# Period and share of the chunks that go through the TensorE binning path in the GNN edge loop

A Trainium2 kernel in raw Bass, reviewed for correctness before it was run.

## The reference

~~~python
import numpy as np
import jax
import jax.numpy as jnp
def _softmax(x, axis=-1):
    return jax.nn.softmax(x, axis=axis)
def _gelu(x):
    return jax.nn.gelu(x, approximate=True)
def _silu(x):
    return jax.nn.silu(x)
def _sigmoid(x):
    return jax.nn.sigmoid(x)
def _layernorm(x, axis=-1, eps=1e-05):
    m = jnp.mean(x, axis=axis, keepdims=True)
    v = jnp.var(x, axis=axis, keepdims=True)
    return (x - m) / jnp.sqrt(v + eps)
def _scatter_add(tgt, idx, src, axis=0):
    return tgt.at[idx].add(src)
def _segment_sum(src, seg, n):
    return jax.ops.segment_sum(src, seg, n)
kernel_name = 'mk_gnn_preln_d1_gnn_r8_ca77dd'
def setup_inputs(seed: int=0):
    np.random.seed(seed)
    _w = jnp.asarray
    def _rec_inputs():
        import jax
        import jax.numpy as jnp
        _gk = jax.random.key(seed)
        x = -0.000202 + 1 * jax.random.normal(jax.random.fold_in(_gk, 1), (6250, 128), jnp.float32)
        src = jax.random.randint(jax.random.fold_in(_gk, 2), (200000,), 0, 6250, jnp.int32)
        dst = jnp.minimum((6250 * jax.random.uniform(jax.random.fold_in(_gk, 3), (200000,)) ** 2.0).astype(jnp.int32), 49999)
        _o = jnp.argsort(dst, stable=True)
        src = src[_o]
        dst = dst[_o]
        edge_attr_20 = jax.random.uniform(jax.random.fold_in(_gk, 11), (200000, 20), jnp.float32, 0.0, 1)
        edge_weight1 = jax.random.uniform(jax.random.fold_in(_gk, 13), (200000, 1), jnp.float32, 0.0, 1)
        return (x, src, dst, edge_attr_20, edge_weight1)
    x, src, dst, edge_attr_20, edge_weight1 = _rec_inputs()
    def _L0_gnn_setup():
        import jax, jax.numpy as jnp
        import numpy as np
        N_ATOMS = 6250
        N_PAIRS = 200000
        F = 128
        NF = 128
        RBF = 20
        LOG2 = float(np.log(2.0))
        def shifted_softplus(x):
            return jax.nn.softplus(x) - LOG2
        key = jax.random.key(seed)
        ks = jax.random.split(key, 12)
        inv = lambda n: 1.0 / np.sqrt(n)
        return {'atomic_embedding': jax.random.normal(ks[0], (N_ATOMS, F), jnp.float32), 'pair_indices': jax.random.randint(ks[1], (2, N_PAIRS), 0, N_ATOMS, jnp.int32), 'f_ij': jax.random.uniform(ks[2], (N_PAIRS, RBF), jnp.float32), 'f_ij_cutoff': jax.random.uniform(ks[3], (N_PAIRS, 1), jnp.float32), 'W_in': jax.random.normal(ks[4], (F, NF), jnp.float32) * inv(F), 'W_f1': jax.random.normal(ks[5], (RBF, NF), jnp.float32) * inv(RBF), 'b_f1': jnp.zeros((NF,), jnp.float32), 'W_f2': jax.random.normal(ks[6], (NF, NF), jnp.float32) * inv(NF), 'b_f2': jnp.zeros((NF,), jnp.float32), 'W_o1': jax.random.normal(ks[7], (NF, F), jnp.float32) * inv(NF), 'b_o1': jnp.zeros((F,), jnp.float32), 'W_o2': jax.random.normal(ks[8], (F, F), jnp.float32) * inv(F), 'b_o2': jnp.zeros((F,), jnp.float32)}
    _L0_gnn_all = _L0_gnn_setup()
    _L0_gnn_in = {k: v for k, v in _L0_gnn_all.items() if k in ('W_in', 'W_f1', 'b_f1', 'W_f2', 'b_f2', 'W_o1', 'b_o1', 'W_o2', 'b_o2')}
    del _L0_gnn_all
    return {'x': x, 'src': src, 'dst': dst, 'edge_attr_20': edge_attr_20, 'edge_weight1': edge_weight1, 'L0_gnn_W_in': _L0_gnn_in['W_in'], 'L0_gnn_W_f1': _L0_gnn_in['W_f1'], 'L0_gnn_b_f1': _L0_gnn_in['b_f1'], 'L0_gnn_W_f2': _L0_gnn_in['W_f2'], 'L0_gnn_b_f2': _L0_gnn_in['b_f2'], 'L0_gnn_W_o1': _L0_gnn_in['W_o1'], 'L0_gnn_b_o1': _L0_gnn_in['b_o1'], 'L0_gnn_W_o2': _L0_gnn_in['W_o2'], 'L0_gnn_b_o2': _L0_gnn_in['b_o2']}
def reference(x, src, dst, edge_attr_20, edge_weight1, L0_gnn_W_in, L0_gnn_W_f1, L0_gnn_b_f1, L0_gnn_W_f2, L0_gnn_b_f2, L0_gnn_W_o1, L0_gnn_b_o1, L0_gnn_W_o2, L0_gnn_b_o2):
    import jax
    import jax.numpy as jnp
    def _L0_gnn_ref(atomic_embedding, pair_indices, f_ij, f_ij_cutoff, W_in, W_f1, b_f1, W_f2, b_f2, W_o1, b_o1, W_o2, b_o2):
        import jax, jax.numpy as jnp
        import numpy as np
        N_ATOMS = 6250
        N_PAIRS = 200000
        F = 128
        NF = 128
        RBF = 20
        LOG2 = float(np.log(2.0))
        def shifted_softplus(x):
            return jax.nn.softplus(x) - LOG2
        idx_i = pair_indices[0]
        idx_j = pair_indices[1]
        x = atomic_embedding @ W_in
        W_ij = shifted_softplus(f_ij @ W_f1 + b_f1) @ W_f2 + b_f2
        W_ij = W_ij * f_ij_cutoff
        x_ij = x[idx_j] * W_ij
        out = jax.ops.segment_sum(x_ij, idx_i, num_segments=N_ATOMS)
        return shifted_softplus(out @ W_o1 + b_o1) @ W_o2 + b_o2
    edge_index = jnp.stack([src, dst])
    h = jnp.maximum(_layernorm(x, axis=-1), 0.0)
    x = x + _L0_gnn_ref(h, edge_index, edge_attr_20, edge_weight1, L0_gnn_W_in, L0_gnn_W_f1, L0_gnn_b_f1, L0_gnn_W_f2, L0_gnn_b_f2, L0_gnn_W_o1, L0_gnn_b_o1, L0_gnn_W_o2, L0_gnn_b_o2)
    return x
_drawn_inputs = setup_inputs
def setup_inputs(seed=0):
    import zlib
    import numpy as np
    out = dict(_drawn_inputs(seed))
    spreads = {'L0_gnn_b_f1': (0.0, 0.1),
     'L0_gnn_b_f2': (0.0, 0.1),
     'L0_gnn_b_o1': (0.0, 0.1),
     'L0_gnn_b_o2': (0.0, 0.1)}
    factors = {}
    for name, (base, spread) in spreads.items():
        noise = np.random.default_rng([zlib.crc32(name.encode()), seed]).standard_normal(out[name].shape)
        drawn = base * np.exp(spread * noise) if base else spread * noise
        out[name] = jnp.asarray(drawn.astype(out[name].dtype))
    for name, factor in factors.items():
        out[name] = (out[name] * factor).astype(out[name].dtype)
    return out
~~~

## The kernel before

This version passed the check below.

Parts that the change does not touch are left out, as marked.

~~~python
from contextlib import ExitStack
import math
import concourse.bass as bass
from concourse import mybir
P = 128
T = 4
CE = P * T
W = 42
KW = 3 * W
U = 16
ON_PE = (3, 7, 11, 15)
BINS = 16
CAP = 64
FIRST_PEELED = 2
SLOTS = 4
FW = P + 1
def gnn_kernel(nc, x, src, src_cols, dst, dst_cols, attr_cols, cutoff_cols, W_in, W_f1, b_f1, W_f2, b_f2, W_o1, b_o1, W_o2, b_o2, out):
    fp32, bf16, fp16, i32, i16 = (mybir.dt.float32, mybir.dt.bfloat16, mybir.dt.float16, mybir.dt.int32, mybir.dt.int16)
    ALU, ACT, AX = mybir.AluOpType, mybir.ActivationFunctionType, mybir.AxisListType
    N, F = x.shape
    NCH, HALVES, RBF, HALF = attr_cols.shape
    assert HALVES == 2 and HALF == CE // 2 and RBF <= 32 and F == P
    G = -(-NCH // P)
    rows_of = [min(P, NCH - g * P) for g in range(G)]
    NB = -(-N // P)
    NLAST = N - (NB - 1) * P
    NQ = -(-NB // 4)
    EB = 3
    NPC = -(-NB // EB)
    assert NLAST == P or (NB % 4 == 1 and NB % EB == 1)
    ACC_ROWS = -(-(N + P) // (10 * P)) * 10 * P
    LN2 = math.log(2.0)
    NU = NCH // U
    NPE = NU * len(ON_PE)
    NL = NB * P // BINS
    JT = BINS * CAP // P
    PC = 3 * F + 2
    NQU = len(ON_PE)
    assert NU >= FIRST_PEELED + 2 and NL <= 512 and NPE % 4 == 0 and NQU % SLOTS == 0 and JT == 2 * SLOTS and F == P
    acc = [nc.dram_tensor(f"acc{t}", (ACC_ROWS, F), fp32, kind="Internal").ap() for t in range(T)]
    xw_parts = nc.dram_tensor("xw_parts", (3, N, F), fp32, kind="Internal").ap()
    src_rows = nc.dram_tensor("src_rows", (NCH, CE), i16, kind="Internal").ap()
    dst_rows = nc.dram_tensor("dst_rows", (NCH, CE), bf16, kind="Internal").ap()
    ctx = ExitStack()
    with ctx:
        def sb(name, shape, dt=fp32):
            return ctx.enter_context(nc.sbuf_tensor(name, shape, dt))
        def sem(name):
            return ctx.enter_context(nc.semaphore(name))
        def high_half(words):
            return words.bitcast(bf16).rearrange("p (n two) -> p n two", two=2)[:, :, 1]
        ident = sb("ident", [P, P])
        ones = sb("ones", [P, P])
        ones_bf = sb("ones_bf", [P, P], bf16)
        column_no = sb("column_no", [P, P])
        row_no = sb("row_no", [P, 1])
        is_row = sb("is_row", [P, 3])
        weight = sb("weight", [P, 1])
        weight_limit = sb("weight_limit", [P, 1])
        weight_bits = sb("weight_bits", [P, 1], i32)
        later_bf = sb("later_bf", [P, P], bf16)
        counting = sb("counting", [P, BINS * CAP], fp16)
        spare_row = sb("spare_row", [P, 1])
        w_in = sb("w_in", [P, F])
        w_f1 = sb("w_f1", [64 + RBF, F])
        w_f2 = sb("w_f2", [P, F])
        w_o1 = sb("w_o1", [P, F])
        w_o2 = sb("w_o2", [P, F])
        bf1 = sb("bf1", [P, 1])
        bf1_negative = sb("bf1_negative", [P, 1])
        bf1_less_ln2 = sb("bf1_less_ln2", [P, P])
        bo1 = sb("bo1", [P, 1])
        bo1_negative = sb("bo1_negative", [P, 1])
        bo1_less_ln2 = sb("bo1_less_ln2", [P, P])
        bf2_row = sb("bf2_row", [P, F])
        bo2_row = sb("bo2_row", [P, F])
        bf2_hi = sb("bf2_hi", [P, F], bf16)
        bf2_mid = sb("bf2_mid", [P, F], bf16)
        bf2_rest = sb("bf2_rest", [P, F])
        bf2_sum = sb("bf2_sum", [P, F])
        bf2_parts = sb("bf2_parts", [P, T, F], bf16)
        stats = sb("stats", [P, NB, 6])
        meanvar = sb("meanvar", [P, NB, 2])
        std = sb("std", [P, NB])
        rstd = sb("rstd", [P, NB])
        region1 = sb("region1", [P, max(3 * G * CE, BINS * NL)])
        src_int = region1[:, 0:NCH * T].bitcast(i32).rearrange("p (c t) -> p c t", t=T)
        dst_f = region1[:, G * CE:2 * G * CE].rearrange("p (g e) -> p g e", g=G)
        accT = region1[:, 0:BINS * NL].rearrange("p (b l) -> p b l", b=BINS)
        pe_src, local_i, bit_i = (region1[:, 2 * G * CE + k * NPE * T:2 * G * CE + (k + 1) * NPE * T].bitcast(i32).rearrange("p (n t) -> p n t", t=T) for k in range(3))
        bin_f = region1[:, 2 * G * CE + 3 * NPE * T:2 * G * CE + 4 * NPE * T].rearrange("p (n t) -> p n t", t=T)
        assert 4 * NPE * T <= G * CE
        region2 = sb("region2", [P, max(NB * F, 4 * T * EB * F, 14 * CE + 6 * T)])
        normed = region2[:, 0:NB * F].rearrange("p (b f) -> p b f", f=F)
        hidden_exp, hidden, xg, same = (
            region2[:, k * 2 * CE:(k + 1) * 2 * CE].rearrange("p (h e) -> p h e", h=2) for k in range(4))
        message = region2[:, 14 * CE - 6 * CE:14 * CE - 4 * CE + 2 * T].rearrange("p (h t c) -> p h t c", h=2, t=T)
        summed = region2[:, 10 * CE + 2 * T:14 * CE + 6 * T].rearrange("p (s t c) -> p s t c", s=4, t=T)
        acc_sb = region2[:, 0:4 * T * EB * F].rearrange("p (h t n) -> p h t n", h=4, t=T)
        region3 = sb("region3", [P, max(2 * G * CE, T * BINS * CAP, T * NPE * BINS // 2)])
        chunk_i = region3[:, 0:2 * G * CE].bitcast(i32).rearrange("p (k g e) -> p k g e", k=2, g=G)
        in_bin = region3[:, 0:T * NPE * BINS // 2].bitcast(bf16).rearrange("p (t n b) -> p t n b", t=T, b=BINS)
        place = region3[:, 0:T * BINS * CAP].bitcast(bf16).rearrange("p (h t n) -> p h t n", h=2, t=T)
        hid_o = region3[:, 0:2 * EB * F].rearrange("p (h n) -> p h n", h=2)
        parts = sb("parts", [P, 2, 3, 4, F])
        region4 = sb("region4", [P, max(NB * F, SLOTS * JT * PC // 2, 4 * T * F)])
        xs = region4[:, 0:NB * F].rearrange("p (b f) -> p b f", f=F)
        binned = region4[:, 0:SLOTS * JT * PC // 2].bitcast(bf16).rearrange("p (h j c) -> p h j c", h=SLOTS, j=JT)
        gathered = region4[:, 0:4 * T * F].rearrange("p (s t f) -> p s t f", s=4, t=T)
        region5 = sb("region5", [P, max(G * CE, 2 * T * PC, 2 * EB * F)])
        src_16 = region5[:, 0:G * CE // 2].bitcast(i16).rearrange("p (g e) -> p g e", g=G)
        dst_rel = region5[:, G * CE // 2:G * CE].bitcast(bf16).rearrange("p (g e) -> p g e", g=G)
        payload = region5[:, 0:2 * T * PC].rearrange("p (h t c) -> p h t c", h=2, t=T)
        out_sb = region5[:, 0:2 * EB * F].rearrange("p (h b f) -> p h b f", h=2, b=EB)
        ZB = 10
        assert ACC_ROWS // P % ZB == 0
        NZ = ACC_ROWS // P // ZB
        region6 = sb("region6", [P, max(ZB * F, 4 * EB * F) + G * 2 * P])
        zeros = region6[:, 0:ZB * F]
        diag = region6[:, max(ZB * F, 4 * EB * F):].rearrange("p (g k n) -> p g k n", g=G, k=2)
        total, totalT = (region6[:, k * 2 * EB * F:(k + 1) * 2 * EB * F].rearrange("p (h n) -> p h n", h=2) for k in range(2))
        region7 = sb("region7", [P, max(2 * 4 * P, SLOTS * NL, 2 * EB * F)])
        hT = region7[:, 0:2 * 4 * P].rearrange("p (h n) -> p h n", h=2)
        in_node = region7[:, 0:SLOTS * NL].bitcast(bf16).rearrange("p (q h l) -> p q h l", q=2, h=SLOTS)
        log_o = region7[:, 0:2 * EB * F].rearrange("p (h n) -> p h n", h=2)
        dst_min = sb("dst_min", [P, G])
        dst_max = sb("dst_max", [P, G])
        spread = sb("spread", [P, G])
        src_col = sb("src_col", [P, NCH, T])
        cut_col = sb("cut_col", [P, NCH, T])
        row_in_window = sb("row_in_window", [P, 1])
        past_second = sb("past_second", [P, 1])
        base_row = sb("base_row", [1, G * P], i32)
        widest = sb("widest", [1, 2])
        narrow = sb("narrow", [1, 1])
        in_order = sb("in_order", [1, 1], i32)
        digits = sb("digits", [P, NPE, T, 2])
        rank = sb("rank", [P, T, NPE])
        place_col = sb("place_col", [P, NPE, T])
        rank_max = sb("rank_max", [P, 1])
        attrT = sb("attrT", [64 + RBF, 4, CE // 2])
        dst_b = sb("dst_b", [P, 4, CE], bf16)
        src_b = sb("src_b", [P, 4, CE], i16)
        xwin = sb("xwin", [P, 4, F])
        dst_now = sb("dst_now", [P, 4, T], i32)
        onehot = sb("onehot", [P, 2, CE], bf16)
        moved = sb("moved", [P, 4, T])
        target = sb("target", [P, 4, T], i32)
        ps_all = ctx.enter_context(nc.psum_tensor("ps", [P, 8, 512], fp32))
        ps = [ps_all[:, i, :] for i in range(8)]
        hidden_ps = ps_all[:, 4:6, 0:CE // 2]
        sums_ps = [ps[0][:, t * FW:(t + 1) * FW] for t in range(T - 1)] + [ps[5][:, CE // 2:CE // 2 + FW]]
        binned_ps = ps[1]
        s_xs = [sem(f"x_loaded{k}") for k in range(4)]
        s_w = sem("weights_loaded")
        s_chunks = [sem("src_loaded"), sem("dst_loaded")]
        s_cols = sem("src_columns_loaded")
        s_cut = sem("cutoff_columns_loaded")
        s_iota = sem("iota_done")
        s_const = sem("constants_ready")
        s_zero = sem("zeros_ready")
        s_accz = sem("accumulators_cleared")
        s_var = sem("variance_ready")
        s_std = sem("std_ready")
        s_chain = sem("dve_chain")
        s_norm = sem("normed_ready")
        s_tr = sem("hT_in_psum")
        s_hT = sem("hT_ready")
        s_xw = sem("xw_in_psum")
        s_part = [sem(f"xw_part{k}_ready") for k in range(3)]
        s_parts = [sem("xw_parts_stored_even"), sem("xw_parts_stored_odd")]
        s_shift = sem("bo1_less_ln2_ready")
        s_bias = sem("bias_sums_in_psum")
        s_biasr = sem("bias_rows_ready")
        s_src16 = sem("src_rows_16_ready")
        s_rel = sem("dst_rows_relative_ready")
        s_rows = sem("chunk_rows_stored")
        s_chf = sem("chunk_rows_float_ready")
        s_col = sem("columns_ready")
        s_diag = sem("diagonals_ready")
        s_bps = sem("bases_in_psum")
        s_base = sem("bases_ready")
        s_inbin = sem("bins_ready")
        s_rkps = sem("ranks_in_psum")
        s_rank = sem("ranks_ready")
        s_rmax = sem("rank_maxima_ready")
        s_rmps = sem("rank_maxima_in_psum")
        s_flag = sem("order_flag_ready")
        s_attr = [sem(f"attr_loaded{k}") for k in range(4)]
        s_dstb = [sem(f"dst_rows_loaded{k}") for k in range(4)]
        s_srcb = [sem(f"src_rows_loaded{k}") for k in range(4)]
        s_xwin = [sem(f"window_loaded{k}") for k in range(4)]
        s_dnow = [sem(f"dst_now_loaded{k}") for k in range(4)]
        s_gath = [sem(f"rows_gathered{k}") for k in range(4)]
        s_scat = [sem(f"scattered{t}") for t in range(T)]
        s_last_sum = sem("last_sums_ready")
        s_hp = sem("hidden_in_psum")
        s_size = sem("hidden_size_ready")
        s_exp = sem("hidden_exp_ready")
        s_log = sem("hidden_log_ready")
        s_h = sem("hidden_ready")
        s_oh = sem("onehot_ready")
        s_same = sem("same_ready")
        s_wcol = sem("message_weights_ready")
        s_last = sem("last_x_reloaded")
        s_go = sem("pool_may_go")
        s_sp_go = sem("sync_may_go")
        s_moved = sem("moved_ready")
        s_idx = sem("targets_ready")
        s_xgp = sem("xg_in_psum")
        s_xg = sem("xg_ready")
# ... lines 212 to 252 left out
        def on_pe(u, k):
            return k % U in ON_PE and (not known(u) or 0 <= u * U + k < NU * U)
        def exists(u, k):
            return not known(u) or 0 <= u * U + k < NCH
        def pool_chunk(u, k):
            return exists(u, k) and not on_pe(u, k)
        def pe_until(u, k):
            if known(u):
                return sum(1 for c in range(min(u * U + k + 1, NU * U)) if c % U in ON_PE)
            q, r = divmod(k, U)
            return (u + q) * len(ON_PE) + sum(1 for n in ON_PE if n <= r)
        def pool_until(u, k):
            if known(u):
                return max(0, min(u * U + k + 1, NCH)) - pe_until(u, k)
            q, r = divmod(k, U)
            return (u + q) * (U - len(ON_PE)) + (r + 1 - sum(1 for n in ON_PE if n <= r))
        def wait(eng, semaphore, value):
            if CUR[0] and value <= 0:
# ... lines 271 to 278 left out
        def src_rows_until(u, k):
            if known(u):
                return sum(1 for c in range(k % 4, u * U + k + 1, 4) if c % U not in ON_PE or c >= NU * U)
            q, r = divmod(k, U)
            ours = [n for n in range(k % 4, U, 4) if n not in ON_PE]
            return (u + q) * len(ours) + sum(1 for n in ours if n <= r)
        BINNED_AT = {4: (0,), 5: (1, 2), 6: (3, 4), 7: (5, 6), 8: (7,)}
        NODES_AT = ((5, 0, (3, 2)), (6, 0, (1, 0)), (7, 1, (3, 2)), (8, 1, (1, 0)))
        DENSE_AT = ((7, 0), (9, 1))
        ADDED_AT = ((8, 0), (10, 1))
        LAST_DENSE = NU * U - U + ON_PE[-1] + DENSE_AT[-1][0]
        EXTRA = 2 * (SLOTS - 1)
        def tile_of(kk_slot, i):
            return (2 * kk_slot + i) % JT
        def binnings(u, k):
            jobs = []
            for off in sorted(BINNED_AT, reverse=True):
                if (k - off) % U in ON_PE and on_pe(u, k - off):
                    jobs += [(pe_until(u, k - off) - 1, ON_PE.index((k - off) % U) % SLOTS, i) for i in BINNED_AT[off]]
            return jobs
        def dense_jobs(u, k, table, lag):
            jobs = []
            for off, i, *more in sorted(table, reverse=True):
                if (k - off) % U in ON_PE and on_pe(u, k - off):
                    jobs.append((pe_until(u, k - off) - 1, ON_PE.index((k - off) % U) % SLOTS, i, *more))
            if known(u):
                e = u * U + k - LAST_DENSE - 1 - lag
# ... lines 306 to 353 left out
        CUR = [0]
# ... lines 355 to 664 left out
        def _(dve):
# ... lines 666 to 670 left out
            V = nc.vector
# ... lines 672 to 762 left out
            def bins():
                dve.wait_ge(s_cols, 16)
                dve.wait_ge(s_src16, G)
                dve.wait_ge(s_iota, 3)
                for r, k in enumerate(ON_PE):
                    last = V.tensor_copy(pe_src[:, :, :].rearrange("p (u r) t -> p u r t", r=len(ON_PE))[:, :, r, :],
                                         src_int[:, 0:NU * U, :].rearrange("p (u k) t -> p u k t", k=U)[:, :, k, :])
                link(last)
# ... lines 771 to 838 left out
            def hybrid_work():
                def places(u, n, tiles):
                    kk = pe_until(u, n) - 1
                    h = ON_PE.index(n % U) % 2
                    if tiles[0] == 0:
                        wait(dve, s_binps, (kk - 1) * JT)
# ... lines 845 to 847 left out
                def step(u, k):
# ... lines 849 to 879 left out
                    if exists(u, n):
# ... lines 881 to 884 left out
                        if on_pe(u, n):
                            kk = pe_until(u, n) - 1
                            wait(dve, s_binps, (kk - 1) * JT)
                            V.tensor_tensor(payload[:, ON_PE.index(n % U) % 2, :, 0:F], filtered, gate, ALU.mult).then_inc(s_msg, 1)
                            places(u, n, (0, 1))
                        else:
                            V.tensor_tensor(message[:, n % 2, :, 0:F], filtered, gate, ALU.mult).then_inc(s_msg, 1)
                    n = k - 1
                    if on_pe(u, n):
                        kk = pe_until(u, n) - 1
                        h = ON_PE.index(n % U) % 2
                        whole, middle, low = (payload[:, h, :, i * F:(i + 1) * F] for i in range(3))
                        def top(i):
# ... lines 898 to 995 left out
        def _(pe):
            MM, TR = nc.tensor.matmul, nc.tensor.transpose
# ... lines 998 to 1176 left out
_WEIGHTS = ['L0_gnn_W_in', 'L0_gnn_W_f1', 'L0_gnn_b_f1', 'L0_gnn_W_f2', 'L0_gnn_b_f2', 'L0_gnn_W_o1', 'L0_gnn_b_o1',
            'L0_gnn_W_o2', 'L0_gnn_b_o2']
def kernel(**inputs):
# ... lines 1180 to 1206 left out
    for name, a in laid.items():
        a = _np.ascontiguousarray(a)
        arrays[f"in_{name}_dram"] = a
        args.append(nc.dram_tensor(f"in_{name}_dram", a.shape, _mybir.dt.from_np(a.dtype), kind="ExternalInput").ap())
    shape = arrays["in_x_dram"].shape
    args.append(nc.dram_tensor("out_dram", shape, _mybir.dt.float32, kind="ExternalOutput").ap())
# ... lines 1213 to 1216 left out
~~~

## The change

The edge loop handles 512 edges per chunk. It sends some chunks to a TensorE path that bins rows by `src` and accumulates on chip, and the others to the GpSimd scatter path. The change shortens the unit from 16 chunks to 12 and keeps four TensorE chunks per unit, spaced evenly three apart. TensorE's share rises from a quarter to a third, which takes load off the scatter path. All sizes and counts that change follow from `U` and `ON_PE`.

~~~diff
--- before.py
+++ after.py
@@ -6,10 +6,10 @@
 T = 4
 CE = P * T
 W = 42
 KW = 3 * W
-U = 16
-ON_PE = (3, 7, 11, 15)
+U = 12
+ON_PE = (2, 5, 8, 11)
 BINS = 16
 CAP = 64
 FIRST_PEELED = 2
 SLOTS = 4
~~~

## The check

The check is the build for the chip, then a run in the instruction-level simulator with its race detector on. The run must end, and the outputs must be finite and agree with the reference within bounds. The ways it can end:

A. it passes
B. a data race: two accesses to the same memory (SBUF, PSUM or DRAM) that nothing orders, a PSUM bank conflict among them
C. a semaphore race: a wait that different increments can meet, or an increment or clear that is not ordered with a wait and can change what the wait sees
D. deadlock or hang: instructions wait on each other for ever, whether the build finds the cycle, the simulator stops, or the run times out
E. NaN or inf turns up in an output or on the way
F. wrong values: finite, but they differ from the reference by more than the check allows
G. a read of memory that was never written or still holds another tile's data, or an access out of bounds
H. the build refuses the kernel: no space, an operand or instruction that the hardware rules do not allow, or a check of the builder such as low-precision accumulation
I. the chip stops the program with an error

## The review, before the run

**Sizes.** 200000 edges give `NCH` = 391 and `G` = 4. `NU` goes from 24 to 32 and `NPE` from 96 to 128. `NU * U` stays 384, so the tail of seven chunks and `LAST_DENSE` = 392 do not move.

- `assert 4 * NPE * T <= G * CE` holds exactly, 2048 against 2048. These `region1` slices end at 6144 of 6272 words.
- `in_bin` needs 4·128·16/2 = 4096 words, exactly `region3`.
- `digits`, `rank` and `place_col` grow by 2 KiB per partition in all. The listed tensors come to about 185 KiB, which fits.
- If the ranks are taken a quarter of `NPE` at a time, they need 32·16 = 512 fp32 columns. That is exactly the 2 KiB bank given in the Trainium skill's "PSUM — Partial Sum Buffer". The code for this is not shown.
- The other assertions hold: `NPE % 4`, `NQU % SLOTS`, `JT == 2 * SLOTS`, `NU >= 4`.

**Rings.** 12 is a multiple of 4 and 2, so `k % 4` and `n % 2` stay consistent across units. The TensorE chunks now fall in all four residues instead of only residue 3. `src_rows_until` counts this generally, as do `pool_until` and `pe_until`. `payload` and `binned` use `ON_PE.index(...)`, which still alternates properly.

**Dense, node and add schedules.** With spacing 3, `DENSE_AT` runs at +7 and +9, then +10 and +12 for the next chunk. `ADDED_AT` runs at +8 and +10, then +11 and +13. `NODES_AT` overlaps only at +8, where the reverse sort puts the older job first. All three stay in chunk order. A `binned` slot is rewritten 12 steps later. Its last tile is read at +18 and rewritten at +20, so that distance is sound.

**Binning schedule, the least trusted place.** `BINNED_AT = {4: (0,), 5: (1, 2), 6: (3, 4), 7: (5, 6), 8: (7,)}` covers offsets 4 to 8. At spacing 4, two chunks meet only at +8, and `sorted(BINNED_AT, reverse=True)` emits old tile 7 before new tile 0. The stream is therefore strictly `kk * JT + i`.

At spacing 3 the chunks overlap on two steps. Take chunks 2 and 5:
- Step 9 emits tiles 5 and 6 of chunk 2, then tile 0 of chunk 5.
- Step 10 emits tile 7 of chunk 2, then tiles 1 and 2 of chunk 5.

Tile 0 of the new chunk now precedes tile 7 of the old one, and this repeats for every pair.

The counts assume the old order. `binnings` returns the chunk number `kk` with each tile, and the visible wait is `wait(dve, s_binps, (kk - 1) * JT)`. All tiles share the single bank `binned_ps = ps[1]`, so each must wait until the previous one is evacuated. If that wait is `kk * JT + i`, tile 0 of `kk` = 1 needs eight evacuations. Only seven tiles have been issued, and the eighth stands behind it in TensorE's own program. The evacuating engine would likewise wait for count 9 when only 7 can arrive. Neither side moves.

The DVE wait also breaks. For `kk` = 2 it wants 8, which seven tiles of chunk 0 plus one of chunk 1 supply. `payload` could then be overwritten before tile 7 reads it. This becomes a data race if the evacuation waits do not stop the program first.

There is a second possible cycle. The payload of the chunk at step k0 needs the binning of two TensorE chunks earlier to be finished. That tile 7 used to fall at step k0, since k0 − 8 + 8 = k0. Now it falls at k0 − 6 + 8 = k0 + 2. TensorE may need DVE's result for k0 to get that far, because the filter bank can hold only one chunk.

**Numerics.** A TensorE chunk still puts 512 edges over 16 bins with `CAP` 64, about 32 per bin. The arithmetic is unchanged.

The hidden waits are the only uncertainty. The visible count already contradicts the new order, so a pass would need counts that do not depend on job order.

A 6%, B 13%, C 3%, D 67%, E 1%, F 4%, G 2%, H 4%, I 0%.

Forecast: D.

## The result

The version deadlocked.

~~~text
DeadlockException: Deadlock detected!
simulate(): machine quiescent with 43 timeline(s) still parked — deadlock:
  core 0 I-10434: parked on SemWait { wait: SyncWait { sync_type: semaphore, id: 183, ant_name: Some("targets_ready"), wait_mode: sem_ge_imm, wait_value: Some(6), wait_reg: None }, receive_overhead_ns: 8 }
  core 0 I-17055: parked on SemWait { wait: SyncWait { sync_type: semaphore, id: 194, ant_name: Some("binned_in_psum"), wait_mode: sem_ge_imm, wait_value: Some(7), wait_reg: None }, receive_overhead_ns: 8 }
  core 0 I-17057: parked on DeviceAcquire { device: Engine { engine: Activation, component: WAIT_STAGE }, role: OTHER, parts: DeviceParts { mask: 65535, mode: 0 } }
  core 0 I-17059: parked on DeviceAcquire { device: Engine { engine: Activation, component: WAIT_STAGE }, role: OTHER, parts: DeviceParts { mask: 65535, mode: 0 } }
  core 0 I-28169: parked on SemWait { wait: SyncWait { sync_type: semaphore, id: 194, ant_name: Some("binned_in_psum"), wait_mode: sem_ge_imm, wait_value: Some(8), wait_reg: None }, receive_overhead_ns: 7 }
  core 0 I-28170: parked on DeviceAcquire { device: Engine { engine: DVE, component: WAIT_STAGE }, role: OTHER, parts: DeviceParts { mask: 65535, mode: 0 } }
  core 0 I-40236: parked on DeviceAcquire { device: Engine { engine: PE, component: WAIT_STAGE }, role: OTHER, parts: DeviceParts { mask: 65535, mode: 0 } }
  core 0 I-40236: parked on SemWait { wait: SyncWait { sync_type: semaphore, id: 187, ant_name: Some("message_ready"), wait_mode: sem_ge_imm, wait_value: Some(9), wait_reg: None }, receive_overhead_ns: 29 }
  core 0 I-40237: parked on DeviceAcquire { device: Engine { engine: PE, component: WAIT_STAGE }, role: OTHER, parts: DeviceParts { mask: 65535, mode: 0 } }
  core 0 I-40238: parked on DeviceAcquire { device: Engine { engine: PE, component: WAIT_STAGE }, role: OTHER, parts: DeviceParts { mask: 65535, mode: 0 } }
  core 0 I-40239: parked on DeviceAcquire { device: Engine { engine: PE, component: WAIT_STAGE }, role: OTHER, parts: DeviceParts { mask: 65535, mode: 0 } }
  core 0 I-40240: parked on DeviceAcquire { device: Engine { engine: PE, component: WAIT_STAGE }, role: OTHER, parts: DeviceParts { mask: 65535, mode: 0 } }
  core 0 I-40242: parked on DeviceAcquire { device: Engine { engine: PE, component: WAIT_STAGE }, role: OTHER, parts: DeviceParts { mask: 65535, mode: 0 } }
  core 0 I-40243: parked on DeviceAcquire { device: Engine { engine: PE, component: WAIT_STAGE }, role: OTHER, parts: DeviceParts { mask: 65535, mode: 0 } }
[cut]
~~~

## The repair

A later version passed the same check. Against the failing version:

~~~diff
--- before.py
+++ after.py
@@ -1,20 +1,20 @@
 from contextlib import ExitStack
 import math
 import concourse.bass as bass
 from concourse import mybir
 P = 128
 T = 4
 CE = P * T
 W = 42
 KW = 3 * W
-U = 12
-ON_PE = (2, 5, 8, 11)
+U = 28
+ON_PE = (3, 6, 10, 13, 17, 20, 24, 27)
 BINS = 16
 CAP = 64
 FIRST_PEELED = 2
 SLOTS = 4
 FW = P + 1
 def gnn_kernel(nc, x, src, src_cols, dst, dst_cols, attr_cols, cutoff_cols, W_in, W_f1, b_f1, W_f2, b_f2, W_o1, b_o1, W_o2, b_o2, out):
     fp32, bf16, fp16, i32, i16 = (mybir.dt.float32, mybir.dt.bfloat16, mybir.dt.float16, mybir.dt.int32, mybir.dt.int16)
     ALU, ACT, AX = mybir.AluOpType, mybir.ActivationFunctionType, mybir.AxisListType
     N, F = x.shape
@@ -276,19 +276,19 @@
         def after_slot(eng, semaphores, u, k, dmas=1):
             if not known(u) or u * U + k >= 0:
                 wait(eng, semaphores[k % 4], (u * (U // 4) + k // 4 + 1) * 16 * dmas)
         def src_rows_until(u, k):
             if known(u):
                 return sum(1 for c in range(k % 4, u * U + k + 1, 4) if c % U not in ON_PE or c >= NU * U)
             q, r = divmod(k, U)
             ours = [n for n in range(k % 4, U, 4) if n not in ON_PE]
             return (u + q) * len(ours) + sum(1 for n in ours if n <= r)
-        BINNED_AT = {4: (0,), 5: (1, 2), 6: (3, 4), 7: (5, 6), 8: (7,)}
+        BINNED_AT = {4: (0, 1, 2), 5: (3, 4, 5), 6: (6, 7)}
         NODES_AT = ((5, 0, (3, 2)), (6, 0, (1, 0)), (7, 1, (3, 2)), (8, 1, (1, 0)))
         DENSE_AT = ((7, 0), (9, 1))
         ADDED_AT = ((8, 0), (10, 1))
         LAST_DENSE = NU * U - U + ON_PE[-1] + DENSE_AT[-1][0]
         EXTRA = 2 * (SLOTS - 1)
         def tile_of(kk_slot, i):
             return (2 * kk_slot + i) % JT
         def binnings(u, k):
             jobs = []
~~~

## Which parts matter

Each of these was run through the same check:

- only the part of the repair at lines 10 to 11 (from `U = 12`) of the failing version: deadlocked, as before
- only the part of the repair at lines 285 to 285 (from `BINNED_AT = {4: (0,), 5: (1, 2), 6: (3, 4), 7: (5, 6), 8: (7,)}`) of the failing version: passed the check

## Why

The fault is the pairing of `ON_PE = (2, 5, 8, 11)` with a `BINNED_AT` table sized for spacing 4. That table spreads the eight binning tiles of a TensorE chunk over offsets 4 to 8.

**The waits.** Each chunk raises `s_msg` once, in either branch of the printed DVE code. Counted from chunk 0, the ninth increment belongs to chunk 8. That is the third TensorE chunk (2, 5, 8), so `kk` = 2. Directly before its payload multiply stands `wait(dve, s_binps, (kk - 1) * JT)`, which is 8. The tool shows exactly these values: one waiter on `message_ready` for 9 with PE instructions queued, and one on `binned_in_psum` for 8 with a DVE instruction queued. Matching `s_msg` and `s_binps` to those names is inference, because their definitions are left out.

**When the count can reach 8.** The table gives these jobs:
- step 6: tile 0 of chunk 2 (one so far)
- step 7: tiles 1 and 2 (three)
- step 8: tiles 3 and 4 (five)
- step 9: tiles 5 and 6 of chunk 2, then tile 0 of chunk 5 (eight)

The eighth increment therefore falls in step 9, one step after k0 = 8. In the passing version the third TensorE chunk is 11, and the eighth job is tile 7 of chunk 3, at step 3 + 8 = 11 = k0.

**The cycle.**
- Another waiter, with Activation instructions queued, still wants `binned_in_psum` at 7, so at most six binnings are done.
- TensorE issues in order. Its wait for the ninth message therefore stands ahead of the seventh and eighth binnings.
- On DVE, the wait for the eighth binning stands ahead of the multiply that gives the ninth message.
- TensorE waits for DVE's message, and DVE waits for binnings behind TensorE's wait.
- The Activation wait for 7 is held up behind the same TensorE wait. The `targets_ready` wait is probably a consequence too, though its producer is left out.

The out-of-order job, tile 0 of chunk 5, is the eighth. The machine stopped before it.

**The repair.** Run alone, the `BINNED_AT` line passed with `U = 12` kept. It puts all tiles at offsets 4 to 6. At spacing 3 the old chunk's last tile falls at +6 and the next chunk's first at +7, so the order is strict again. Chunk 2's tile 7 falls at step 8 = k0, the distance of the passing version. This is a cure: no wait line was changed, and the jobs were moved to where the waits expect them.

The constants `U = 28` and the new `ON_PE`, run alone, deadlocked as before. They still contain spacings of 3. With the old table, the sixteenth job, which the payload of chunk 13 waits for, falls at step 14, again one step after k0. They are not needed for the cure; they choose another period and share for TensorE.

**Not settled.** TensorE's wait for the ninth message is in left-out lines; reuse of a filter bank would explain it. An evacuation wait on DVE could also have the value 8. The deadlock message of the constants-only run is not printed, so its exact cycle is open.

## On a chip

The program should hang on a chip as well: the cycle lies in semaphore waits of the code, each standing ahead of the increment the other needs. This rests on the code, the tool message and the Trainium skill's "Debugging Trainium Hangs", which lists an unsatisfiable set of semaphore waits as a cause of hangs; a chip run is not run.

## The review in hindsight

The forecast was right, and the place named as least trusted was the line that cures the fault when changed alone. Tabulating the jobs per step at spacing 3 decided it.

The weighting of mechanisms was off. The review led with reordering: "Tile 0 of the new chunk now precedes tile 7 of the old one". The run stopped with fewer than seven binnings done, before that out-of-order job, which is the eighth.

The cycle that occurred is the one offered second: "TensorE may need DVE's result for k0 to get that far". Its distance, "k0 + 2", is counted to tile 7. The semaphore counts jobs, and the eighth job is tile 0 of chunk 5 at step 9, so the count arrives at k0 + 1.

The review had the deciding wait, `(kk - 1) * JT` = 8 for `kk` = 2, but used that value only for a possible data race; its second cycle rests on the same dependency, counted to tile 7. Setting that wait against the step at which the eighth increment falls, before and after the change, shows the slip from k0 to k0 + 1 from printed lines. Which TensorE wait closes the cycle stood in left-out lines.

## What to carry to other kernels

When the spacing of special trips in a software pipeline shrinks, check every table of step offsets whose span was fitted to the old spacing; asserts on sizes do not cover it. For each cross-engine wait, compute the step at which the awaited count is reached and compare it with the step of the waiter, before and after the change. A slip of one step closed a cycle here. Moving the jobs back to the old distance cured it, while changing only the period and positions to those of the repair did not.
